# A change to a kernel

A Trainium2 kernel in raw Bass. Each change is traced through the code before it is run; then its result is given, and at the end why.

## The inputs

The reference program's inputs, by name, type and shape:

~~~text
x: float32 [16, 128, 128]
ctx_1024: float32 [16, 120, 128]
L0_attn_wq_c: float32 [128]
L0_attn_wq_b: float32 [128]
L0_attn_wk_c: float32 [128]
L0_attn_wk_b: float32 [128]
L0_attn_wv_c: float32 [128]
L0_attn_wv_b: float32 [128]
L0_attn_wo_c: float32 [128]
L0_attn_wo_b: float32 [128]
L0_xattn_w_sim: float32 [384]
L0_xattn_b_sim: float32 [1]
L0_xattn_W_qv: float32 [512, 128]
L0_xattn_b_qv: float32 [128]
L0_ffn_gate_w: float32 [8, 128]
L0_ffn_gate_b: float32 [8]
L0_ffn_w1: float32 [8, 128, 512]
L0_ffn_b1: float32 [8, 512]
L0_ffn_w3: float32 [8, 128, 512]
L0_ffn_b3: float32 [8, 512]
L0_ffn_w2: float32 [8, 256, 128]
L0_ffn_b2: float32 [8, 128]
L0_ffn_sw1: float32 [128, 512]
L0_ffn_sb1: float32 [512]
L0_ffn_sw3: float32 [128, 512]
L0_ffn_sb3: float32 [512]
L0_ffn_sw2: float32 [256, 128]
L0_ffn_sb2: float32 [128]
~~~

## The kernel

This version passes the check below. Parts that the changes do not touch are left out, as marked.

~~~python
from contextlib import ExitStack
import numpy as np
import concourse.bass as bass
from concourse import mybir
F32 = mybir.dt.float32
F32R = mybir.dt.float32r
BF16 = mybir.dt.bfloat16
I32 = mybir.dt.int32
ALU = mybir.AluOpType
ACT = mybir.ActivationFunctionType
AX = mybir.AxisListType
P = 128
B = 16
D = 128
NC = 120
NC1 = NC + 1
H, HD = 16, 8
E = 8
I2, I = 512, 256
G4 = 4
NG = B // G4
U = 4
HG = H // U
RQ = 3 * HD
RM = RQ + 2
SCALE = float(HD) ** -0.5
EPS = 1e-5
ALPHA, LIMIT = 1.702, 7.0
BIG = 1e30
SG = 2
NA = B - G4 * SG
NR = (2 * B * P + E * (P - 1)) // P
NE = (2 * (NG - 1) * G4 * P - E * (P - 1)) // P
NT = NR + NA
BROWS = ((E + 1) * I2 // P, (E + 1) * I2 // P, (E + 1) * D // P)
LEAD = 7
GROUP_STEPS = {-4: 0, -2: 1, 2: 2}
SPILL_SLOTS = (-1, 3)
FIRST_SLOT, LAST_SLOT = -G4 * U - 4, 72
EARLY = (7,)
MIDDLE = (5, 6)
PREP_SLOT = -11
X_SLOTS = {-7: 1, 1: 2, 9: 3}
BIAS_SLOTS = {7: 0, 11: 1, 15: 2}
SHARED_SLOT, SHARED_SLOTS, SHARED_DOWN = 25, 20, 9
PAD_LOAD = 11
LAST_ROUTING = {6: (0,), 7: (1,), 8: (2,), 9: (3,), 10: (4, 5), 11: (6,), 12: (7,), 13: (8,)}
LAST_COUNT, LAST_TILES = 11, 14
LAST_SCATTER = {3: (0, 1), 4: (2,), 5: (3,), 6: (4, 5), 7: (6,), 8: (7,)}
RING, XRING = 4, 8
XW = D + 2
CAP = B * P + P
DUMMY = E * CAP
TOKENS = B * P
SMALL = 10
LATE_COUNT, COUNT_STEP = 7, 13
ROUTE_STEPS = 10
UP_SLOTS = {**{15 + 4 * e: e for e in range(E - 2)}, 67: E - 2, 68: E - 1}
DOWN_SLOTS = {17 + 4 * k: (2 * k, 2 * k + 1) for k in range(E // 2)}
ROUTE_SLOT = 25
FFN_SLOT = 67
EARLY_TILES = ROUTE_SLOT + G4 * U * (NG - 2) + ROUTE_STEPS - 1
def decoder_layer(nc, x, ctx_1024, wq_c, wq_b, wk_c, wk_b, wv_c, wv_b, wo_c, wo_b, w_sim, b_sim, W_qv, b_qv,
                  gate_w, gate_b, w1, b1, w3, b3, w2, b2, sw1, sb1, sw3, sb3, sw2, sb2, out):
    circ_scr = nc.dram_tensor("circ_scr", (4, 2 * D), F32)
    bias_scr = nc.dram_tensor("bias_scr", (3, sum(BROWS), P), BF16)
    parts_scr = nc.dram_tensor("parts_scr", (NG, 2, H, 3, HD, G4 * P), F32)
    xs = nc.dram_tensor("xs", (DUMMY + P, XW), F32)
    ys = nc.dram_tensor("ys", (2 * TOKENS, D), F32)
    ctx = ExitStack()
    with ctx:
        def sb(name, shape, dt=F32):
            return ctx.enter_context(nc.sbuf_tensor(name, shape, dt))
        def ps(name, shape):
            return ctx.enter_context(nc.psum_tensor(name, shape, F32))
        def sem(name):
            return ctx.enter_context(nc.semaphore(name))
        ident = sb("ident", [P, P])
        before = sb("before", [P, P])
        ones = sb("ones", [P, P])
# ... lines 81 to 93 left out
        bo_row = sb("bo_row", [P, D])
        bqv_row = sb("bqv_row", [P, D])
        gateb_row = sb("gateb_row", [P, E])
        ctx_sb = sb("ctx_sb", [NC1, B, D])
        wqv = sb("wqv", [P, 4, D])
        wsim = sb("wsim", [P, 3])
        bsim = sb("bsim", [P, 1])
# ... lines 101 to 112 left out
        X = sb("X", [P, B, D])
        X2 = sb("X2", [P, B, XW])
        X2T = sb("X2T", [P, 2, P])
        XT = sb("XT", [P, 2, G4 * P])
# ... lines 117 to 122 left out
        Vz = sb("Vz", [P, 2, HG, U, 32])
        PT = sb("PT", [P, 4, HG * P])
        negmax = sb("negmax", [P, 2, H])
        max_pad = sb("max_pad", [P, P], F32R)
        max_parts = max_pad[:, 0:2 * H].rearrange("p (k h) -> p k h", k=2)
        ident_r = sb("ident_r", [P, P], F32R)
        maxT = sb("maxT", [2 * H, 2, P])
        inv_den = sb("inv_den", [P, 2, P])
        attnT = sb("attnT", [P, 2, P])
        XB = sb("XB", [P, 2, D])
        R = sb("R", [P, 2, D])
        stats = sb("stats", [P, 2, 6])
        meanvar = sb("meanvar", [P, 2, 2])
        vareps = sb("vareps", [P, 2])
        rstd = sb("rstd", [P, 2])
        stats2 = sb("stats2", [P, 2, 6])
        meanvar2 = sb("meanvar2", [P, 2, 2])
        vareps2 = sb("vareps2", [P, 2])
        rstd2 = sb("rstd2", [P, 2])
        X1 = sb("X1", [P, 2, D])
        X1T = sb("X1T", [P, 2, P])
        X1B = sb("X1B", [P, 2, D])
        Aexp = sb("Aexp", [P, 2, NC])
        Asum = sb("Asum", [P, 2])
        Ainv = sb("Ainv", [P, 2])
        A = sb("A", [P, 2, NC1])
        AT = sb("AT", [NC1, 2, P])
        top = sb("top", [1, 2])
        batt = sb("batt", [P, 2, P])
        batt_sum = sb("batt_sum", [1, 2])
        batt_inv = sb("batt_inv", [P, 2])
        batt_col = sb("batt_col", [P, 2])
        hqT = sb("hqT", [P, 2, P])
        hq_x = sb("hq_x", [P, 2, P])
        hc = sb("hc", [P, 2])
        wx = sb("wx", [P, 2, D])
        logit = sb("logit", [P, B, E])
        rexp = sb("rexp", [P, G4, E])
        biased = sb("biased", [P, G4, E])
        cand = sb("cand", [P, G4, E])
        both = sb("both", [P, G4, E])
        pick = sb("pick", [P, 2, G4, E])
        picked_of = sb("picked_of", [P, 2, G4, E])
# ... lines 166 to 185 left out
        XR = sim_add[:].rearrange("p b j -> p (b j)")[:, 0:XRING * XW].rearrange("p (r x) -> p r x", r=XRING)
        XH = sb("XH", [P, 2, 3 * P])
# ... lines 188 to 196 left out
        YO = sim_rhs[:].rearrange("p b j -> p (b j)")[:, 0:RING * D].rearrange("p (r x) -> p r x", r=RING)
        Z = X
        Y = [t[:].bitcast(F32).rearrange("p k j (c n) -> p (k j c) n", n=D) for t in (Qst, Kst)]
# ... lines 200 to 209 left out
        pX = ps("pX", [P, 2, 512])
        s_x = [sem(f"s_x{g}") for g in range(NG)]
        s_circw = sem("s_circw")
        s_circ = sem("s_circ")
        s_small = sem("s_small")
        s_qkb = sem("s_qkb")
        s_ctx = sem("s_ctx")
# ... lines 217 to 233 left out
        s_out = sem("s_out")
        c_pool = sem("c_pool")
        c_ident = sem("c_ident")
        c_flip = sem("c_flip")
        circ_ps, circ_sb = sem("circ_ps"), sem("circ_sb")
        c_zero = sem("c_zero")
        c_kdiag = sem("c_kdiag")
        c_v = sem("c_v")
        c_pad = sem("c_pad")
        c_identr = sem("c_identr")
        c_bias = sem("c_bias")
        xT_ps, xT_sb = sem("xT_ps"), sem("xT_sb")
        qk_ps, hi_sb, lo_sb = sem("qk_ps"), sem("hi_sb"), sem("lo_sb")
        v_ps, v_sb = sem("v_ps"), sem("v_sb")
        xb_sb = sem("xb_sb")
        s_ps, max_sb = sem("s_ps"), sem("max_sb")
        mx_parts = sem("mx_parts")
        mxT_ps, mxT_sb = sem("mxT_ps"), sem("mxT_sb")
        sT_ps, p_sb, pv_ps = sem("sT_ps"), sem("p_sb"), sem("pv_ps")
        inv_sb, attn_sb = sem("inv_sb"), sem("attn_sb")
        o_ps, mv_sb, ve_sb, rs_sb, x1_sb = (sem(n) for n in ("o_ps", "mv_sb", "ve_sb", "rs_sb", "x1_sb"))
        x1T_ps, x1T_sb, x1b_sb = sem("x1T_ps"), sem("x1T_sb"), sem("x1b_sb")
        sim_ps, nm_sb, ae_sb, ai_sb, a_sb = (sem(n) for n in ("sim_ps", "nm_sb", "ae_sb", "ai_sb", "a_sb"))
        aT_ps, top_sb, be_sb, bi_sb, aT_sb = (sem(n) for n in ("aT_ps", "top_sb", "be_sb", "bi_sb", "aT_sb"))
        hq_ps, hq_sb, hqx_sb = sem("hq_ps"), sem("hq_sb"), sem("hqx_sb")
        hc_ps, hc_sb, wx_sb = sem("hc_ps"), sem("hc_sb"), sem("wx_sb")
        x2_ps, mv2_sb, ve2_sb, rs2_sb, x2_sb = (sem(n) for n in ("x2_ps", "mv2_sb", "ve2_sb", "rs2_sb", "x2_sb"))
        x2T_ps, x2T_sb = sem("x2T_ps"), sem("x2T_sb")
        gwT_ps, gwT_sb = sem("gwT_ps"), sem("gwT_sb")
        cT_ps, cT_sb, sr_sb = (sem(n) for n in ("cT_ps", "cT_sb", "sr_sb"))
        bias_step = sem("bias_step")
        lg_ps, lg_sb, rt, rlog_sb, rexp_sb, picked, cnt_ps, cnt_sb, slots_sb, tab_sb, pad_sb, marked = (
            sem(n) for n in ("lg_ps", "lg_sb", "rt", "rlog_sb", "rexp_sb", "picked", "cnt_ps", "cnt_sb", "slots_sb", "tab_sb", "pad_sb", "marked"))
        t_ps, xh_sb, a_ps, b_ps, up1_sb, prod_sb = (sem(n) for n in ("t_ps", "xh_sb", "a_ps", "b_ps", "up1_sb", "prod_sb"))
        g_sb, lin_gate_sb, th_sb, h_sb, y_ps, y_sb = (sem(n) for n in ("g_sb", "lin_gate_sb", "th_sb", "h_sb", "y_ps", "y_sb"))
        f1_sb, f3_sb, fs_sb, fm_sb, fv_sb, fr_sb, fo_sb, fo2_sb = (
            sem(n) for n in ("f1_sb", "f3_sb", "fs_sb", "fm_sb", "fv_sb", "fr_sb", "fo_sb", "fo2_sb"))
        block = ctx.enter_context(nc.Block())
        def chain_steps(n):
            t, j = n // U, n % U
            found = [(t - 2, 4 + j)] + ([(t - 3, 8)] if j == 0 else [])
            if j:
                found.append((t - 1, j))
            return [(b, k) for b, k in found if 0 <= b < B]
        def group_step(n):
            for g in range(NG):
                if n - G4 * U * (g - 1) in GROUP_STEPS:
                    return g, GROUP_STEPS[n - G4 * U * (g - 1)]
            return None
        def count_step(g):
            return COUNT_STEP if g < NG - 2 else LATE_COUNT
        def scatter_slot(g):
            return G4 * U * g + ROUTE_SLOT + count_step(g) + 3
        def scatters(g, n):
            i = n - scatter_slot(g)
            if g == NG - 2 and i >= G4:
                return [k for k in (2 * i - G4, 2 * i - G4 + 1) if k < 2 * G4]
            return [i] if 0 <= i < 2 * G4 else []
        def logit_bank(b):
            return pM[:, 0:E] if b < B - 2 else pX[:, b % 2, 0:E]
        def count_bank(g):
            return pM[:, 0:2 * G4 * E] if g < NG - 1 else pX[:, 1, 0:2 * G4 * E]
        def sum_bank(b):
            g, c = divmod(b, G4)
            if g == NG - 1 and c >= 2:
                return pT[:, 0, (c - 2) * D:(c - 1) * D]
            return (pX, pS)[g // 2][:, g % 2, c * D:(c + 1) * D]
        def sum_pieces(g):
            first = g * G4
            if g < NG - 1:
                return [((pX, pS)[g // 2][:, g % 2, :], slice(first, first + G4))]
            return [(pS[:, 1, 0:2 * D], slice(first, first + 2)), (pT[:, 0, 0:2 * D], slice(first + 2, first + G4))]
        def shared_batch(pos):
            return G4 * SG + pos
        def shared_use(n):
            g, i = divmod(n - SHARED_SLOT, SHARED_SLOTS)
            if not 0 <= g < SG or i % 2 or i == 16:
                return None
            return (g, 8) if i == 2 * SHARED_DOWN else (g, i // 2)
        def x2T(b):
            return x2_of[b // G4][:, qcols(b)] if b < G4 * SG else X2T[:, b % 2, :]
        def scat_sem(g):
            return s_scat_last if g == NG - 1 else s_scat
        def qcols(b):
            return slice((b % G4) * P, (b % G4 + 1) * P)
        @block.sync
        def _(sp):
# ... lines 321 to 323 left out
            def load_x(g):
                sp.dma_start(X[:, G4 * g:G4 * g + G4, :], x[G4 * g:G4 * g + G4].rearrange("b s d -> s b d")).then_inc(s_x[g], 16)
# ... lines 326 to 332 left out
            small = [(bv_row[:], bass.AP(wv_b.tensor, 0, [[0, P], [1, D]])), (bo_row[:], bass.AP(wo_b.tensor, 0, [[0, P], [1, D]])),
                     (bqv_row[:], bass.AP(b_qv.tensor, 0, [[0, P], [1, D]])), (gateb_row[:], bass.AP(gate_b.tensor, 0, [[0, P], [1, E]])),
                     (wqv[:], W_qv.rearrange("(k p) n -> p k n", p=P)),
                     (bsim[0:1, :], b_sim.rearrange("(p o) -> p o", o=1)), (gw_sb[:], gate_w)]
            small += [(wsim[:, k:k + 1], w_sim[k * P:(k + 1) * P].rearrange("(p o) -> p o", o=1)) for k in range(3)]
            for to, src in small:
                sp.dma_start(to, src).then_inc(s_small, 16)
            def spill(g, i):
                sp.wait_ge(lo_sb, 2 * g + i + 1)
                for r, part in enumerate(((0, 0, 1), (0, 1, 0))[i]):
                    sp.dma_start(parts_scr.ap()[g, i, :, r], (qk_hi, qk_lo)[part][:, i, :].bitcast(F32)).then_inc(s_parts[i], 16)
            def parts_of(b, i, hg, batches=1):
                return parts_scr.ap()[b // G4, i, U * hg:U * (hg + 1), :, :, (b % G4) * P:(b % G4 + batches) * P].rearrange(
                    "h r d n -> (r d) h n")
            def q_stack(h):
                if h == 0:
                    sp.wait_ge(c_pool, 1)
                if h >= 2:
                    sp.wait_ge(s_ps, 2 * U * (h - 1))
                sp.wait_ge(s_parts[0], 48 * (h // 2 + 1))
                for hg in range(HG):
                    sp.dma_start(Qst[32 * hg:32 * hg + RQ, h % 2, :, :].bitcast(F32),
                                 parts_of(2 * h, 0, hg, 2)).then_inc(s_qst[h % 2], 16)
            def k_stack(h):
                if h >= 2:
                    sp.wait_ge(sT_ps, 2 * U * (h - 1))
                sp.wait_ge(s_parts[1], 48 * (h // 2 + 1))
                for hg in range(HG):
                    sp.dma_start(Kst[32 * hg:32 * hg + RQ, h % 2, :, :].bitcast(F32),
                                 parts_of(2 * h, 1, hg, 2)).then_inc(s_kst[h % 2], 16)
            def k_diag(b):
                if b == 0:
                    sp.wait_ge(c_kdiag, 1)
                if b >= 2:
                    sp.wait_ge(s_ps, U * (b - 1))
                sp.wait_ge(s_parts[1], 48 * (b // G4 + 1))
                for hg in range(HG):
                    sp.dma_start(Kdiag[32 * hg:32 * hg + RQ, b % 2, :, hg, :].bitcast(F32),
                                 parts_of(b, 1, hg)).then_inc(s_kdiag[b % 2], 16)
            def q_diag(b):
                if b == 0:
                    sp.wait_ge(c_pool, 2)
                if b >= 2:
                    sp.wait_ge(sT_ps, U * (b - 1))
                sp.wait_ge(s_parts[0], 48 * (b // G4 + 1))
                for hg in range(HG):
                    sp.dma_start(Qdiag[32 * hg:32 * hg + RQ, b % 2, :, hg, :].bitcast(F32),
                                 parts_of(b, 0, hg)).then_inc(s_qdiag[b % 2], 16)
            def max_rows(b):
                sp.wait_ge(mxT_sb, b + 1)
                if b >= 2:
                    sp.wait_ge(sT_ps, U * (b - 1))
                for part in range(2):
                    sp.dma_start(Qdiag[RQ + part:RQ + part + 1, b % 2, :, :, :].rearrange("p j g n -> p (j g) n").bitcast(F32),
                                 maxT[H * part:H * (part + 1), b % 2, :]).then_inc(s_maxrow[b % 2], 16)
            def up_weights(e, done):
                a, c = (w1[e], w3[e]) if e < E else (sw1, sw3)
                sp.dma_start(W1[:, e * I2:(e + 1) * I2], a).then_inc(done, 16)
                sp.dma_start(W3[:, e * I2:(e + 1) * I2], c).then_inc(done, 16)
            def down_weights(e, done):
                sp.dma_start(W2[:, e * I:(e + 1) * I].rearrange("p (k n) -> p k n", k=2),
                             (w2[e] if e < E else sw2).rearrange("(k p) n -> p k n", p=P)).then_inc(done, 16)
            def load(r):
                row = sp.value_load(row_of[0:1, bass.ds(r, 1)], min_val=0, max_val=DUMMY)
                if r >= XRING:
                    q = r - XRING
                    sp.wait_ge(t_ps, NA + q + 1)
                    sp.wait_ge(s_ysc[q % RING], 16 * (q // RING + 1))
                sp.dma_start(XR[:, r % XRING, :], xs.ap()[bass.ds(row, P), :]).then_inc(s_load[r % XRING], 16)
# ... lines 402 to 478 left out
        def _(pool):
            pool.memset(bsim[:], 0.0).then_inc(c_zero, 1)
            pool.memset(ident[:], 0.0).then_inc(c_ident, 1)
            pool.memset(ctx_sb[0:1], 0.0).then_inc(c_pad, 1)
            pool.memset(flip, 0.0).then_inc(c_flip, 1)
            pool.memset(ones[:], 1.0)
            pool.memset(pad_row[:], 0.0).then_inc(c_zero, 1)
            pool.wait_ge(c_ident, 1)
            pool.affine_select(out=ident[:], in_=ident[:], compare_op=ALU.not_equal, fill=1.0, base=0,
                               pattern=[[-1, P]], channel_multiplier=1).then_inc(c_ident, 1)
            pool.wait_ge(c_flip, 1)
            pool.affine_select(out=flip, in_=flip, compare_op=ALU.not_equal, fill=1.0, base=1 - P,
# ... lines 491 to 522 left out
            def root(ag, ve, rs, mv, out_ve, out_rs, b):
                p = b % 2
                pool.wait_ge(ag, 2 * (b + 1))
                pool.tensor_scalar(out_ve[:, p:p + 1], mv[:, p, 1:2], EPS, None, ALU.add).then_inc(ve, 1)
                pool.wait_ge(ve, b + 1)
                pool.tensor_tensor(out_rs[:, p:p + 1], out_ve[:, p:p + 1], neg_half[:], ALU.pow).then_inc(rs, 1)
            def mark(g, k):
                if k == 0:
                    pool.wait_ge(slots_sb, g + 1)
                    pool.wait_ge(x2_sb, G4 * (g + 1))
                else:
                    pool.wait_ge(scat_sem(g), 16 * G4 * (2 * g + 1 if g < NG - 1 else 1))
                rows = X2[:, g * G4:(g + 1) * G4, :]
                pool.tensor_copy(rows[:, :, D:D + 1].rearrange("p b o -> p (b o)").bitcast(I32), dest[:, k, g * G4:(g + 1) * G4])
                pool.tensor_copy(rows[:, :, D + 1:D + 2].rearrange("p b o -> p (b o)"),
                                 weight[:, k, g * G4:(g + 1) * G4]).then_inc(marked, 1)
                pool.wait_ge(marked, 2 * g + k + 1)
            def scatter(g, i):
                k, b = i // G4, g * G4 + i % G4
                if i % G4 == 0:
                    mark(g, k)
                pool.indirect_dma_start(xs.ap(), bass.IndirectOffsetOnAxis(ap=slot[:, k, b:b + 1], axis=0),
                                        X2[:, b, :], None).then_inc(scat_sem(g), 16)
            def add_shared(g):
                if g < SG:
                    pool.wait_ge(f_out, 9 * (g + 1))
                else:
                    pool.wait_ge(y_sb, G4 * (g - SG + 1))
                pool.tensor_tensor(Z[:, g * G4:(g + 1) * G4, :], Z[:, g * G4:(g + 1) * G4, :], X2[:, g * G4:(g + 1) * G4, 0:D],
                                   ALU.add).then_inc(f1_sb, 1)
            for n in range(FIRST_SLOT, LAST_SLOT + 1):
                for b, k in chain_steps(n):
                    p = b % 2
                    if k == 1:
                        root(mv_sb, ve_sb, rs_sb, meanvar, vareps, rstd, b)
                    elif k == 2:
                        pool.wait_ge(x1_sb, b + 1)
                        if b >= 2:
                            pool.wait_ge(x2_ps, b - 1)
                        pool.tensor_tensor(X1B[:, p, :], X1[:, p, :], bqv_row[:], ALU.add).then_inc(x1b_sb, 1)
                    elif k == 5:
                        pool.wait_ge(hq_sb, b + 1)
                        pool.tensor_tensor(hq_x[:, p, :], X1T[:, p, :], hqT[:, p, :], ALU.mult).then_inc(hqx_sb, 1)
                    elif k == 7:
                        root(mv2_sb, ve2_sb, rs2_sb, meanvar2, vareps2, rstd2, b)
                for g in range(NG - 1):
                    for i in scatters(g, n):
                        scatter(g, i)
                if n % U == 0 and 0 <= n // U < B:
                    b = n // U
                    if b == 0:
                        pool.wait_ge(s_small, 16 * SMALL)
                    if b % G4 == 0:
                        pool.wait_ge(s_x[b // G4], 16)
                    if b >= 2:
                        pool.wait_ge(o_ps, b - 1)
                    pool.tensor_tensor(XB[:, b % 2, :], X[:, b, :], bo_row[:], ALU.add).then_inc(xb_sb, 1)
                for g in range(SG):
                    if n == SHARED_SLOT + SHARED_SLOTS * g + 2 * SHARED_DOWN + 4:
                        add_shared(g)
                if n == 24:
                    pool.wait_ge(s_biasf, 96)
                    pool.tensor_copy(bparts[:, 0, :], bias_f[:]).then_inc(bias_step, 1)
                    for part in (1, 2):
                        pool.wait_ge(bias_step, 2 * part - 1)
                        pool.tensor_tensor(bias_f[:], bias_f[:], bparts[:, part - 1, :], ALU.subtract).then_inc(bias_step, 1)
                        pool.wait_ge(bias_step, 2 * part)
                        pool.tensor_copy(bparts[:, part, :], bias_f[:]).then_inc(bias_step, 1)
            def place(i):
                pool.wait_ge(y_sb, NA + 1 + i)
                pool.indirect_dma_start(ys.ap(), bass.IndirectOffsetOnAxis(ap=XR[:, i % XRING, D:D + 1].bitcast(I32), axis=0),
                                        YO[:, i % RING, :], None, bounds_check=2 * TOKENS - 1,
                                        oob_is_err=False).then_inc(s_ysc[i % RING], 16)
            for g in range(SG, NG):
                add_shared(g)
# ... lines 598 to 613 left out
        def _(act):
            def context(q):
                act.wait_ge(cT_ps, q + 1)
                act.wait_ge(sr_sb, q + 1)
                act.activation(sim_add[:, 4 * q:4 * q + 4, :], pX[:, q % 2, 0:4 * NC1].rearrange("p (b j) -> p b j", b=4)[:, :, 1:NC1],
                               ACT.Identity, bias=bsim[:], scale=wsim[:, 1:2]).then_inc(cT_sb, 1)
# ... lines 620 to 634 left out
            def exps(u):
                act.wait_ge(sT_ps, u + 1)
                if u >= 3:
                    act.wait_ge(pv_ps, u - 2)
                act.activation(PT[:, u % 3, :], pT[:, 0, :], ACT.Exp, scale=SCALE).then_inc(p_sb, 1)
            def chain(b, k):
                p = b % 2
                if k == 2:
                    act.wait_ge(x1T_ps, b + 1)
                    act.copy(X1T[:, p, :], pX[:, p, 0:P]).then_inc(x1T_sb, 1)
                elif k == 3:
                    act.wait_ge(nm_sb, b + 1)
# ... lines 647 to 685 left out
            def copy_logits(b):
                act.wait_ge(lg_ps, b + 1)
                act.copy(logit[:, b, :], logit_bank(b)).then_inc(lg_sb, 1)
            def front(n):
# ... lines 690 to 709 left out
                if shared_use(n - 1):
                    shared_up(*shared_use(n - 1))
            def tile(m, p, i, first=False, tanh=True, up=True, y=True):
                act.wait_ge(t_ps, m + 2)
                if first:
# ... lines 715 to 731 left out
            def tile_static(m):
                tile(m, m % 2, m - 2 - NA, first=m < 2, tanh=1 <= m <= NT, up=0 <= m < NT, y=m >= 2)
            def route_exp(g):
                act.wait_ge(rlog_sb, g + 1)
                act.activation(rexp[:], logit[:, g * G4:(g + 1) * G4, :], ACT.Exp).then_inc(rexp_sb, 1)
            act.wait_ge(c_ident, 2)
            act.copy(ident_r[:], ident[:]).then_inc(c_identr, 1)
            for n in range(FIRST_SLOT, LAST_SLOT + 1):
                if n == PREP_SLOT:
# ... lines 741 to 762 left out
        def _(dve):
            def context(q):
                dve.wait_ge(cT_ps, q + 1)
                dve.tensor_scalar(sim_rhs[:, 4 * q:4 * q + 4, :], pX[:, q % 2, 0:4 * NC1].rearrange("p (b j) -> p b j", b=4)[:, :, 1:NC1],
                                  wsim[:, 2:3], wsim[:, 0:1], ALU.mult, ALU.add).then_inc(sr_sb, 1)
            def group(g, k):
                if k:
                    i = k - 1
                    dve.wait_ge(hi_sb, 2 * g + i + 1)
                    dve.scalar_tensor_tensor(out=qk_lo[:, i, :], in0=pM[:], scalar=qk_bias[:, i:i + 1],
                                             in1=qk_hi[:, i, :].bitcast(F32), op0=ALU.add, op1=ALU.subtract).then_inc(lo_sb, 1)
            def values(b):
                dve.wait_ge(v_ps, b + 1)
                if b == 0:
                    dve.wait_ge(c_v, 1)
                if b >= 2:
                    dve.wait_ge(pv_ps, U * (b - 1))
                to = bass.AP(Vz, (b % 2) * HG * U * 32, [[2 * HG * U * 32, P], [U * 32, HG], [32 + HD, U], [1, HD]])
                dve.tensor_tensor(to, pM[:, 0:D].rearrange("p (g j d) -> p g j d", g=HG, j=U),
                                  bv_row[:].rearrange("p (g j d) -> p g j d", g=HG, j=U), ALU.add).then_inc(v_sb, 1)
            def row_max(u):
# ... lines 784 to 788 left out
                if j == U - 1:
# ... lines 790 to 796 left out
                    dve.tensor_tensor(max_parts[:, 1, :], negmax[:, b % 2, :], max_parts[:, 0, :].bitcast(F32),
                                      ALU.subtract).then_inc(mx_parts, 1)
            def denominators(b):
                dve.wait_ge(pv_ps, U * (b + 1))
                dve.reciprocal(inv_den[:, b % 2, :], pO[:, P:2 * P]).then_inc(inv_sb, 1)
            def attention_out(b):
                p = b % 2
                dve.wait_ge(inv_sb, b + 1)
                dve.tensor_tensor(attnT[:, p, :], pO[:, 0:P], inv_den[:, p, :], ALU.mult).then_inc(attn_sb, 1)
            def norm_stats(b, st, mv, s_src, s_mv):
                p = b % 2
                dve.wait_ge(s_src, b + 1)
                dve.bn_stats(st[:, p, :], pX[:, p, 0:D]).then_inc(s_mv, 1)
                dve.wait_ge(s_mv, 2 * b + 1)
                dve.bn_aggr(mv[:, p, :], st[:, p, :]).then_inc(s_mv, 1)
            def chain_a(b, k):
                p = b % 2
                if k == 1:
                    norm_stats(b, stats, meanvar, o_ps, mv_sb)
                elif k == 3:
                    dve.wait_ge(sim_ps, b + 1)
                    dve.tensor_reduce(out=A[:, p, 0:1], in_=pX[:, p, 0:NC], axis=AX.X, op=ALU.max,
                                      negate=True).then_inc(nm_sb, 1)
                elif k == 4:
                    dve.wait_ge(aT_ps, b + 1)
                    dve.tensor_reduce(out=top[:, p:p + 1], in_=pX[0:1, p, 0:P], axis=AX.X, op=ALU.min).then_inc(top_sb, 1)
                elif k == 6:
                    dve.wait_ge(hc_sb, b + 1)
                    dve.scalar_tensor_tensor(out=wx[:, p, :], in0=wqv[:, 3, :], scalar=hc[:, p:p + 1], in1=wqv[:, 0, :],
                                             op0=ALU.mult, op1=ALU.add).then_inc(wx_sb, 1)
                elif k == 7:
                    norm_stats(b, stats2, meanvar2, x2_ps, mv2_sb)
            def chain_b(b, k):
                p = b % 2
                if k == 1:
                    dve.wait_ge(rs_sb, b + 1)
                    dve.tensor_scalar(X1[:, p, :], pX[:, p, 0:D], meanvar[:, p, 0:1], rstd[:, p:p + 1], ALU.subtract,
                                      ALU.mult).then_inc(x1_sb, 1)
                elif k == 3:
                    dve.wait_ge(ae_sb, b + 1)
                    dve.reciprocal(Ainv[:, p:p + 1], Asum[:, p:p + 1]).then_inc(ai_sb, 1)
                    dve.wait_ge(ai_sb, b + 1)
                    dve.tensor_scalar(A[:, p, 1:NC1], Aexp[:, p, :], Ainv[:, p:p + 1], None, ALU.mult).then_inc(a_sb, 1)
                elif k == 7:
                    dve.wait_ge(rs2_sb, b + 1)
                    dve.tensor_scalar(X2[:, b, 0:D], pX[:, p, 0:D], meanvar2[:, p, 0:1], rstd2[:, p:p + 1], ALU.subtract,
                                      ALU.mult).then_inc(x2_sb, 1)
            def front(n):
                steps = chain_steps(n)
# ... lines 846 to 886 left out
            def shared_hidden(g, i):
                c, step = i // 4, i % 4
                done = 9 * g + i
                if i < 8 and step == 3:
                    dve.wait_ge(f_th, 2 * g + c + 1)
                    dve.scalar_tensor_tensor(out=lin_g, in0=hidT[c], scalar=1.0, in1=lin_g, op0=ALU.add,
                                             op1=ALU.mult).then_inc(f_lin, 1)
                    dve.wait_ge(f_out, done + 1)
                    dve.tensor_scalar(lin_l, lin_l, LIMIT, -LIMIT, ALU.min, ALU.max).then_inc(f_lin, 1)
                    dve.wait_ge(f_lin, 2 * (2 * g + c + 1))
                    dve.scalar_tensor_tensor(out=hidT[c], in0=lin_l, scalar=1.0, in1=lin_g, op0=ALU.add,
                                             op1=ALU.mult).then_inc(f_hid, 1)
# ... lines 899 to 912 left out
            def link(ins):
                steps_done[0] += 1
                ins.then_inc(rt, 1)
                dve.wait_ge(rt, steps_done[0])
            def over_e(t):
                return t[:].rearrange("p (b o) -> p b o", o=1).to_broadcast([P, G4, E])
            def of_e(t):
                return bass.AP(t, 0, [[E, P], [0, G4], [1, E]])
            def over_k(t):
                return bass.AP(t, 0, [[G4 * E, P], [0, 2], [E, G4], [1, E]])
            def largest(g):
                dve.wait_ge(lg_sb, G4 * (g + 1))
                if g:
                    dve.wait_ge(rexp_sb, g)
                here = logit[:, g * G4:(g + 1) * G4, :]
                link(dve.tensor_reduce(out=rtop[:], in_=here, axis=AX.X, op=ALU.max))
                dve.tensor_tensor(here, here, over_e(rtop), ALU.subtract).then_inc(rlog_sb, 1)
            def choose_a(src):
                link(dve.tensor_reduce(out=rtop[:], in_=src[:], axis=AX.X, op=ALU.max))
                link(dve.tensor_tensor(cand[:], src[:], over_e(rtop), ALU.is_ge))
                link(dve.tensor_tensor(cand[:], cand[:], of_e(iota8), ALU.mult))
            def choose_b(k):
                link(dve.tensor_reduce(out=rtop[:], in_=cand[:], axis=AX.X, op=ALU.min))
                link(dve.tensor_tensor(pick[:, k], of_e(iota8), over_e(rtop), ALU.is_equal))
            def softmax_and_bias(g):
                dve.wait_ge(rexp_sb, g + 1)
                link(dve.tensor_reduce(out=rtop[:], in_=rexp[:], axis=AX.X, op=ALU.add))
                link(dve.reciprocal(rinv[:], rtop[:]))
                link(dve.tensor_tensor(biased[:], rexp[:], over_e(rinv), ALU.mult))
                link(dve.tensor_tensor(biased[:], biased[:], of_e(gateb_row), ALU.add))
            def weights(g):
                link(dve.tensor_tensor(picked_of[:], pick[:], over_k(rexp), ALU.mult))
                link(dve.tensor_reduce(out=weight_f[:], in_=picked_of[:], axis=AX.X, op=ALU.add))
                link(dve.scalar_tensor_tensor(out=weight[:, :, g * G4:(g + 1) * G4], in0=weight_f[:], scalar=0.5,
                                              in1=bass.AP(rinv, 0, [[G4, P], [0, 2], [1, G4]]), op0=ALU.mult, op1=ALU.mult))
            def first_rows(g):
                bank = count_bank(g).rearrange("p (k b e) -> p k b e", k=2, b=G4)
                link(dve.tensor_copy(first_row[:, 0, :], region[:] if g == 0 else first_row[:, G4, :]))
                dve.wait_ge(cnt_ps, g + 1)
                for c in range(G4):
                    link(dve.tensor_tensor(first_row[:, c + 1, :], first_row[:, c, :], bank[:, 1, c, :], ALU.add))
                dve.tensor_tensor(cand[:], bank[:, 0], first_row[:, 0:G4, :], ALU.add).then_inc(cnt_sb, 1)
            def choice_rows(g):
                dve.wait_ge(cnt_sb, g + 1)
                link(dve.tensor_tensor(picked_of[:], pick[:], over_k(cand), ALU.mult))
                link(dve.tensor_reduce(out=slot_f[:], in_=picked_of[:], axis=AX.X, op=ALU.add))
                dve.tensor_copy(slot[:, :, g * G4:(g + 1) * G4], slot_f[:]).then_inc(slots_sb, 1)
            def padding_rows():
                dve.tensor_copy(pad_start[:], first_row[0:1, G4, :]).then_inc(pad_sb, 1)
            def round_tiles(half):
                link(dve.tensor_tensor(total[:], first_row[:, G4, :], region[:], ALU.subtract))
                link(dve.tensor_scalar(tiles[:], total[:], 1.0 / P, half, ALU.mult, ALU.add))
                link(dve.tensor_scalar(tiles[:], tiles[:], float(3 << 22), None, ALU.add))
                link(dve.tensor_scalar(tiles[:], tiles[:], float(3 << 22), None, ALU.subtract))
            def first_tiles():
                link(dve.tensor_tensor_scan(tiles_cum[:], ones[:, 0:E], tiles[:], 0.0, ALU.mult, ALU.add))
                link(dve.tensor_tensor(total[:], tiles_cum[:], tiles[:], ALU.subtract))
                link(dve.memset(start[:, E:E + 1], float(DUMMY)))
                link(dve.scalar_tensor_tensor(out=start[:, 0:E], in0=total[:], scalar=float(-P), in1=region[:], op0=ALU.mult, op1=ALU.add))
            def early_tiles():
                round_tiles(-(P - 1) / (2.0 * P))
                first_tiles()
                link(dve.tensor_scalar(used[:], total[:], -1.0, float(NE), ALU.mult, ALU.add))
                link(dve.tensor_tensor(used[:], used[:], tiles[:], ALU.min))
                link(dve.tensor_scalar(used[:], used[:], 0.0, None, ALU.max))
                link(dve.tensor_tensor(step[:], start[:, 1:E + 1], start[:, 0:E], ALU.subtract))
            def late_counts():
                round_tiles((P - 1) / (2.0 * P))
                link(dve.tensor_tensor(tiles[:], tiles[:], used[:], ALU.subtract))
            def late_tiles():
                first_tiles()
                link(dve.scalar_tensor_tensor(out=start[:, 0:E], in0=used[:], scalar=float(P), in1=start[:, 0:E], op0=ALU.mult, op1=ALU.add))
                link(dve.tensor_tensor(step[:], start[:, 1:E + 1], start[:, 0:E], ALU.subtract))
            def tile_experts(first, n):
                link(dve.tensor_tensor(past[:, 0:n], iota_t[:, 0:n].rearrange("p (t o) -> p t o", o=1).to_broadcast([1, n, E]),
                                       bass.AP(tiles_cum, 0, [[E, 1], [0, n], [1, E]]), ALU.is_ge))
                link(dve.tensor_reduce(out=tab_f[:, 0:n], in_=past[:, 0:n], axis=AX.X, op=ALU.add))
                link(dve.tensor_scalar(expert_of[:, NA + first:NA + first + n], tab_f[:, 0:n], float(E - 1), None, ALU.min))
            def tile_rows(first, n):
                link(dve.tensor_tensor(past_step[:, 0:n], past[:, 0:n], bass.AP(step, 0, [[E, 1], [0, n], [1, E]]), ALU.mult))
                link(dve.tensor_reduce(out=row_f[:, 0:n], in_=past_step[:, 0:n], axis=AX.X, op=ALU.add))
                link(dve.scalar_tensor_tensor(out=row_f[:, 0:n], in0=row_f[:, 0:n], scalar=start[0:1, 0:1], in1=iota_rows[:, 0:n],
                                              op0=ALU.add, op1=ALU.add))
                dve.tensor_scalar(row_of[:, first:first + n], row_f[:, 0:n], float(DUMMY), None, ALU.min).then_inc(tab_sb, 1)
# ... lines 997 to 1018 left out
            def final_stats(g):
                dve.wait_ge(f3_sb, g + 1)
                for c in range(G4):
                    dve.bn_stats(stats3[:, g * G4 + c, :], sum_bank(g * G4 + c)).then_inc(fs_sb, 1)
                for c in range(G4):
                    dve.wait_ge(fs_sb, g * G4 + c + 1)
                    dve.bn_aggr(meanvar3[:, g * G4 + c, :], stats3[:, g * G4 + c, :]).then_inc(fm_sb, 1)
# ... lines 1026 to 1029 left out
            for n in range(FIRST_SLOT, LAST_SLOT + 1):
                if n == PREP_SLOT:
                    dve.wait_ge(s_small, 16 * SMALL)
                    for q in range(4):
                        context(q)
# ... lines 1035 to 1072 left out
        def _(pe):
            issued = {"qk": 0, "v": 0, "x": 0, "m": 0, "l": 0, "c": 0}
            def projections_free():
                for s, k in ((xT_sb, "x"), (lo_sb, "qk"), (v_sb, "v"), (mxT_sb, "m"), (lg_sb, "l"), (cnt_sb, "c")):
                    if issued[k]:
                        pe.wait_ge(s, issued[k])
            def group(g, k):
                projections_free()
                if k == 0:
                    pe.wait_ge(s_x[g], 16)
                    pe.wait_ge(c_ident, 2)
                    for c in range(G4):
                        mm = pe.transpose(pM[:, c * P:(c + 1) * P], X[:, g * G4 + c, :], ident[:])
                    mm.then_inc(xT_ps, 1)
                    issued["x"] += 1
# ... lines 1088 to 1096 left out
            def values(b):
                projections_free()
                pe.matmul(pM[:, 0:D], XT[:, (b // G4) % 2, qcols(b)], circ[:, 2, :], start=True, stop=True).then_inc(v_ps, 1)
                issued["v"] += 1
            def scores(u):
                b, j = u // U, u % U
                pe.wait_ge(s_qst[(b // 2) % 2], HG * 16 * (b // 4 + 1))
                pe.wait_ge(s_kdiag[b % 2], HG * 16 * (b // 2 + 1))
                if u >= 2:
                    pe.wait_ge(max_sb, u - 1)
                pe.matmul(pS[:, u % 2, :], Qst[:, (b // 2) % 2, j, (b % 2) * P:(b % 2 + 1) * P],
                          Kdiag[:, b % 2, j, :, :], start=True, stop=True).then_inc(s_ps, 1)
            def scores_less_max(u):
                b, j = u // U, u % U
                pe.wait_ge(s_kst[(b // 2) % 2], HG * 16 * (b // 4 + 1))
                pe.wait_ge(s_qdiag[b % 2], HG * 16 * (b // 2 + 1))
                pe.wait_ge(s_maxrow[b % 2], 2 * 16 * (b // 2 + 1))
                if u >= 1:
                    pe.wait_ge(p_sb, u)
                pe.matmul(pT[:, 0, :], Kst[:, (b // 2) % 2, j, (b % 2) * P:(b % 2 + 1) * P],
                          Qdiag[:, b % 2, j, :, :], start=True, stop=True).then_inc(sT_ps, 1)
            def weighted_values(u):
# ... lines 1119 to 1129 left out
                for hg in range(HG):
                    mm = pe.matmul(pO[32 * hg:32 * hg + 32, P:2 * P], head_ones[:, j, :], PT[:, u % 3, hg * P:(hg + 1) * P],
                                   start=False, stop=(j == U - 1), skip_group_check=True)
                mm.then_inc(pv_ps, 1)
            def max_transposes(b):
                projections_free()
                pe.wait_ge(mx_parts, 2 * (b + 1))
                if b == 0:
                    pe.wait_ge(c_identr, 1)
                pe.matmul(pM[:, 0:P], max_pad[:], ident_r[:], start=True, stop=True).then_inc(mxT_ps, 1)
                issued["m"] += 1
            def logits(b):
                pe.wait_ge(x2T_sb, b + 1)
                if b < B - 2:
                    projections_free()
                    issued["l"] += 1
                pe.matmul(logit_bank(b), x2T(b), gwT[:], start=True, stop=True).then_inc(lg_ps, 1)
            def counts(g):
                pe.wait_ge(picked, g + 1)
                if g < NG - 1:
                    projections_free()
                    issued["c"] += 1
                else:
                    pe.wait_ge(lg_sb, B)
                picks = both[:].rearrange("p b e -> p (b e)")
                pe.matmul(count_bank(g)[:, 0:G4 * E], before[:], picks, start=True, stop=True)
                pe.matmul(count_bank(g)[:, G4 * E:2 * G4 * E], ones[:], picks, start=True, stop=True).then_inc(cnt_ps, 1)
            def chain(b, k):
                p = b % 2
                if k == 1:
# ... lines 1160 to 1163 left out
                    pe.wait_ge(xb_sb, b + 1)
                    pe.matmul(pX[:, p, 0:D], ident[:], XB[:, p, :], start=True, stop=False)
                    pe.wait_ge(attn_sb, b + 1)
                    pe.matmul(pX[:, p, 0:D], attnT[:, p, :], circ[:, 3, :], start=False, stop=True).then_inc(o_ps, 1)
                elif k == 2:
                    pe.wait_ge(x1_sb, b + 1)
                    pe.transpose(pX[:, p, 0:P], X1[:, p, :], ident[:]).then_inc(x1T_ps, 1)
                elif k == 3:
                    pe.wait_ge(x1T_sb, b + 1)
                    pe.wait_ge(sr_sb, 4)
                    pe.matmul(pX[:, p, 0:NC], X1T[:, p, :], sim_rhs[:, b, :], start=True, stop=False)
                    pe.matmul(pX[:, p, 0:NC], ones[:], sim_add[:, b, :], start=False, stop=True).then_inc(sim_ps, 1)
                elif k == 4:
                    pe.wait_ge(a_sb, b + 1)
                    pe.transpose(pX[0:NC1, p, 0:P], A[:, p, :], ident[:]).then_inc(aT_ps, 1)
                elif k == 5:
                    pe.wait_ge(aT_sb, b + 1)
                    pe.wait_ge(s_ctx, 16)
                    pe.matmul(pX[:, p, 0:P], ctx_sb[:, b, :], AT[:, p, :], start=True, stop=True)
                    pe.wait_ge(bi_sb, b + 1)
                    pe.matmul(pX[:, p, P:P + 1], batt[:, p, :], batt_inv[:, p:p + 1], start=True, stop=True).then_inc(hq_ps, 1)
                elif k == 6:
                    pe.wait_ge(hq_sb, b + 1)
                    pe.matmul(pX[:, p, 0:1], X1[:, p, :], batt_col[:, p:p + 1], start=True, stop=True).then_inc(hc_ps, 1)
                elif k == 7:
                    pe.wait_ge(hc_sb, b + 1)
                    pe.wait_ge(x1b_sb, b + 1)
                    pe.matmul(pX[:, p, 0:D], ident[:], X1B[:, p, :], start=True, stop=False)
                    pe.wait_ge(wx_sb, b + 1)
                    pe.wait_ge(hqx_sb, b + 1)
                    pe.matmul(pX[:, p, 0:D], X1T[:, p, :], wx[:, p, :], start=False, stop=False)
                    pe.matmul(pX[:, p, 0:D], hqT[:, p, :], wqv[:, 1, :], start=False, stop=False)
                    pe.matmul(pX[:, p, 0:D], hq_x[:, p, :], wqv[:, 2, :], start=False, stop=True).then_inc(x2_ps, 1)
                elif k == 8:
                    pe.wait_ge(x2_sb, b + 1)
                    pe.transpose(pX[:, p, 0:P], X2[:, b, 0:D], ident[:]).then_inc(x2T_ps, 1)
            def front(n):
                steps = chain_steps(n)
                if group_step(n) and group_step(n)[1] == 0:
                    group(*group_step(n))
                if 0 <= n + LEAD < U * B:
                    scores(n + LEAD)
                if n >= -3 and n % U == 1 and (n + 3) // U < B:
                    max_transposes((n + 3) // U)
                for b, k in steps:
                    if k in EARLY:
                        chain(b, k)
                if 0 <= n < U * B:
                    scores_less_max(n)
# ... lines 1213 to 1232 left out
            def shared(g, i):
# ... lines 1234 to 1239 left out
                if i == 8:
# ... lines 1241 to 1244 left out
                    for c in range(G4):
                        here = pT[:, 1, c * D:(c + 1) * D]
                        for k in range(2):
                            pe.matmul(here, hidT[k][:, c * P:(c + 1) * P], W2[:, E * I + k * D:E * I + (k + 1) * D], start=(k == 0),
                                      stop=False)
                        mm = pe.matmul(here, bias_rows[:, 2, :], bias3[:, E * D:(E + 1) * D], start=False, stop=True)
                    mm.then_inc(f_ps, 1)
                else:
# ... lines 1253 to 1256 left out
            def tile(m, p, rows, loaded, e_up, e_y, hidden=True, up=True, y=True):
# ... lines 1258 to 1263 left out
                if hidden:
                    for k in range(2):
                        mm = pe.transpose(pO[:, k * P:(k + 1) * P], hid[:, p, k * P:(k + 1) * P], ident[:])
                if rows is not None:
                    mm = pe.transpose(pO[:, 2 * P:3 * P], rows, ident[:])
                mm.then_inc(t_ps, 1)
                def product(bank, W, k, done, free):
                    if m >= 2:
                        pe.wait_ge(free, m - 1)
                    pe.matmul(bank, XH[:, 1 - p, 2 * P:3 * P], W[:, bass.ds(e_up * I2, I2)], start=True, stop=False)
                    pe.matmul(bank, bias_rows[:, k, :], bias3[:, bass.ds(e_up * I2, I2)], start=False,
                              stop=True).then_inc(done, 1)
                if up:
                    product(pS[:, p, :], W1, 0, a_ps, up1_sb)
                if y:
# ... lines 1279 to 1281 left out
                    for k in range(2):
                        pe.matmul(pM[:, 0:D], XH[:, p, k * P:(k + 1) * P], W2[:, bass.ds(e_y * I + k * D, D)],
                                  start=(k == 0), stop=False)
                    pe.matmul(pM[:, 0:D], bias_rows[:, 2, :], bias3[:, bass.ds(e_y * D, D)], start=False,
                              stop=True).then_inc(y_ps, 1)
                if up:
                    product(pT[:, p, :], W3, 1, b_ps, prod_sb)
            def expert(i):
                return pe.value_load(expert_of[0:1, bass.ds(i, 1)], min_val=0, max_val=E)
            def tile_static(m, e_up=E, e_y=E):
                rows, loaded = None, None
                if NA <= m + 1 < NA + NR:
                    rows, loaded = XR[:, (m + 1 - NA) % XRING, 0:D], m + 1 - NA
                elif m + 1 < NT:
                    rows = X2[:, shared_batch(m + 1), 0:D]
                tile(m, m % 2, rows, loaded, e_up, e_y, hidden=m >= 2, up=0 <= m < NT, y=m >= 2)
            for n in range(FIRST_SLOT, LAST_SLOT + 1):
                if n == PREP_SLOT:
                    pe.wait_ge(s_small, 16 * SMALL)
                    pe.transpose(pX[:, 1, 0:E], gw_sb[:], ident[0:E, 0:E]).then_inc(gwT_ps, 1)
                    pe.wait_ge(c_pad, 1)
                    pe.wait_ge(s_ctx, 16)
                    for q in range(4):
# ... lines 1305 to 1308 left out
                        for c in range(4):
                            mm = pe.transpose(pX[:, q % 2, c * NC1:(c + 1) * NC1], ctx_sb[:, 4 * q + c, :], ident[0:NC1, 0:NC1])
                        mm.then_inc(cT_ps, 1)
                front(n)
# ... lines 1313 to 1338 left out
            for g in range(NG):
                pe.wait_ge(f1_sb, g + 1)
                for bank, here in sum_pieces(g):
                    pe.matmul(bank, ident[:], Z[:, here, :], start=True, stop=False)
            for _ in range(10):
                pe.matmul(pT[:, 1, 0:D], ones[:], ones[:], start=True, stop=True)
            for g in range(NG):
                pe.wait_ge(s_y[g], 32)
                for bank, here in sum_pieces(g):
                    pe.matmul(bank, ident[:], Y[0][:, here, :], start=False, stop=False)
                    mm = pe.matmul(bank, ident[:], Y[1][:, here, :], start=False, stop=True)
                mm.then_inc(f3_sb, 1)
_INS = ["x", "ctx_1024", "L0_attn_wq_c", "L0_attn_wq_b", "L0_attn_wk_c", "L0_attn_wk_b", "L0_attn_wv_c", "L0_attn_wv_b",
# ... lines 1352 to 1354 left out
def kernel(**inputs):
    import concourse.bacc as _bacc
    from concourse.bass_utils import run_bass_kernel_spmd as _run
    nc = _bacc.Bacc("TRN2", target_bir_lowering=False, num_devices=1)
    arrays, args = {}, []
    for name in _INS:
        a = np.ascontiguousarray(inputs[name])
        arrays[f"in_{name}"] = a
        args.append(nc.dram_tensor(f"in_{name}", a.shape, mybir.dt.from_np(a.dtype), kind="ExternalInput").ap())
    args.append(nc.dram_tensor("out_0", (B, P, D), F32, kind="ExternalOutput").ap())
# ... lines 1365 to 1368 left out
~~~

## The check

Each version is built for the chip and then run in the instruction-level simulator with its race detector on. The run must end, and the outputs must be finite and agree with the reference within bounds. A version can fail by a data race, a semaphore race, a deadlock, NaN or inf, wrong values, a read of memory that it has not written, or a refusal by the build. The simulator fills memory that was never written with NaN and refuses most reads of bytes that still belong to an earlier tile. The race detector takes semaphore waits and drains, with what follows from them, as order. Queue order serves between TensorE's matmuls and transposes, except in the row-tile case below; on another engine it does not order a compute instruction's write after an earlier compute instruction's read, whatever the distance. It also counts as data races, when nothing orders them, two engines on one PSUM bank and 32-partition quadrant, reads included; two matmuls from different row tiles of one tiling mode into one bank and quadrant; and two Pool instructions in which different Q7 cores both read or both write the same 16 partitions, the cores being counted from each operand's start partition. A wait on an engine's compute instruction covers its earlier compute instructions. Most reads of SBUF or PSUM bytes last written under another tensor's name are refused, padding included.

## Change 1, to the kernel above

~~~diff
--- before.py
+++ after.py
@@ -141,7 +141,9 @@
         rstd2 = sb("rstd2", [P, 2])
         X1 = sb("X1", [P, 2, D])
         X1T = sb("X1T", [P, 2, P])
-        X1B = sb("X1B", [P, 2, D])
+        ones_b = sb("ones_b", [P, P], BF16)
+        bqv_part = sb("bqv_part", [P, D], BF16)
+        bqv3 = sb("bqv3", [P, D], BF16)
         Aexp = sb("Aexp", [P, 2, NC])
         Asum = sb("Asum", [P, 2])
         Ainv = sb("Ainv", [P, 2])
@@ -252,7 +254,8 @@
         sT_ps, p_sb, pv_ps = sem("sT_ps"), sem("p_sb"), sem("pv_ps")
         inv_sb, attn_sb = sem("inv_sb"), sem("attn_sb")
         o_ps, mv_sb, ve_sb, rs_sb, x1_sb = (sem(n) for n in ("o_ps", "mv_sb", "ve_sb", "rs_sb", "x1_sb"))
-        x1T_ps, x1T_sb, x1b_sb = sem("x1T_ps"), sem("x1T_sb"), sem("x1b_sb")
+        x1T_ps, x1T_sb = sem("x1T_ps"), sem("x1T_sb")
+        wqv_id, bqv_step = sem("wqv_id"), sem("bqv_step")
         sim_ps, nm_sb, ae_sb, ai_sb, a_sb = (sem(n) for n in ("sim_ps", "nm_sb", "ae_sb", "ai_sb", "a_sb"))
         aT_ps, top_sb, be_sb, bi_sb, aT_sb = (sem(n) for n in ("aT_ps", "top_sb", "be_sb", "bi_sb", "aT_sb"))
         hq_ps, hq_sb, hqx_sb = sem("hq_ps"), sem("hq_sb"), sem("hqx_sb")
@@ -555,16 +558,31 @@
                     p = b % 2
                     if k == 1:
                         root(mv_sb, ve_sb, rs_sb, meanvar, vareps, rstd, b)
-                    elif k == 2:
-                        pool.wait_ge(x1_sb, b + 1)
-                        if b >= 2:
-                            pool.wait_ge(x2_ps, b - 1)
-                        pool.tensor_tensor(X1B[:, p, :], X1[:, p, :], bqv_row[:], ALU.add).then_inc(x1b_sb, 1)
                     elif k == 5:
                         pool.wait_ge(hq_sb, b + 1)
                         pool.tensor_tensor(hq_x[:, p, :], X1T[:, p, :], hqT[:, p, :], ALU.mult).then_inc(hqx_sb, 1)
                     elif k == 7:
                         root(mv2_sb, ve2_sb, rs2_sb, meanvar2, vareps2, rstd2, b)
+                if n == 1:
+                    pool.wait_ge(s_small, 16 * SMALL)
+                    pool.wait_ge(c_ident, 2)
+                    pool.tensor_tensor(wqv[:, 0, :], wqv[:, 0, :], ident[:], ALU.add).then_inc(wqv_id, 1)
+                    pool.memset(ones_b[:], 1.0)
+                    pool.memset(bqv3[:], 0.0).then_inc(bqv_step, 1)
+                    pool.wait_ge(bqv_step, 1)
+                    pool.tensor_copy(bqv3[0:1], bqv_row[0:1]).then_inc(bqv_step, 1)
+                    pool.wait_ge(bqv_step, 2)
+                    pool.tensor_copy(bqv_part[:], bqv_row[:]).then_inc(bqv_step, 1)
+                    pool.wait_ge(bqv_step, 3)
+                    pool.tensor_tensor(bqv_row[:], bqv_row[:], bqv_part[:], ALU.subtract).then_inc(bqv_step, 1)
+                    pool.wait_ge(bqv_step, 4)
+                    pool.tensor_copy(bqv3[32:33], bqv_row[32:33]).then_inc(bqv_step, 1)
+                    pool.wait_ge(bqv_step, 5)
+                    pool.tensor_copy(bqv_part[:], bqv_row[:]).then_inc(bqv_step, 1)
+                    pool.wait_ge(bqv_step, 6)
+                    pool.tensor_tensor(bqv_row[:], bqv_row[:], bqv_part[:], ALU.subtract).then_inc(bqv_step, 1)
+                    pool.wait_ge(bqv_step, 7)
+                    pool.tensor_copy(bqv3[64:65], bqv_row[64:65]).then_inc(bqv_step, 1)
                 for g in range(NG - 1):
                     for i in scatters(g, n):
                         scatter(g, i)
@@ -821,6 +839,8 @@
                     dve.wait_ge(aT_ps, b + 1)
                     dve.tensor_reduce(out=top[:, p:p + 1], in_=pX[0:1, p, 0:P], axis=AX.X, op=ALU.min).then_inc(top_sb, 1)
                 elif k == 6:
+                    if b == 0:
+                        dve.wait_ge(wqv_id, 1)
                     dve.wait_ge(hc_sb, b + 1)
                     dve.scalar_tensor_tensor(out=wx[:, p, :], in0=wqv[:, 3, :], scalar=hc[:, p:p + 1], in1=wqv[:, 0, :],
                                              op0=ALU.mult, op1=ALU.add).then_inc(wx_sb, 1)
@@ -1187,8 +1207,9 @@
                     pe.matmul(pX[:, p, 0:1], X1[:, p, :], batt_col[:, p:p + 1], start=True, stop=True).then_inc(hc_ps, 1)
                 elif k == 7:
                     pe.wait_ge(hc_sb, b + 1)
-                    pe.wait_ge(x1b_sb, b + 1)
-                    pe.matmul(pX[:, p, 0:D], ident[:], X1B[:, p, :], start=True, stop=False)
+                    if b == 0:
+                        pe.wait_ge(bqv_step, 8)
+                    pe.matmul(pX[:, p, 0:D], ones_b[:], bqv3[:], start=True, stop=False)
                     pe.wait_ge(wx_sb, b + 1)
                     pe.wait_ge(hqx_sb, b + 1)
                     pe.matmul(pX[:, p, 0:D], X1T[:, p, :], wx[:, p, :], start=False, stop=False)
~~~

### Trace

1. The hunks, in order.
- Hunk 1: drops `X1B` (fp32, [128, 2, 128]); adds `ones_b`, `bqv_part`, `bqv3`, each bf16 [128, 128].
- Hunk 2: drops semaphore `x1b_sb`; adds `wqv_id`, `bqv_step`.
- Hunk 3 (Pool): removes the `k == 2` branch with its waits on `x1_sb` and `x2_ps`. Adds a block at `n == 1` that rewrites `wqv[:, 0, :]`, fills `ones_b` and `bqv3`, and rewrites `bqv_row`.
- Hunk 4 (DVE): `wait_ge(wqv_id, 1)` at `k == 6`, `b == 0`.
- Hunk 5 (PE): the first matmul of `k == 7` becomes `ones_b[:]` by `bqv3[:]` into `pX[:, p, 0:D]`, behind `wait_ge(bqv_step, 8)` at `b == 0`.

2. Space and names. Removed 2 × 128 × 4 = 1024 bytes per partition; added 3 × 256 = 768. One more semaphore net. The diff removes every printed use of `X1B` and `x1b_sb`. The other uses of `wqv` and `bqv_row` would lie in lines left out, and none is assumed.

3. Values. The old group began with `ident.T @ X1B = X1 + bqv_row`. The next matmul is `X1T.T @ wx = X1 @ wx`, with `wx = wqv[:, 3] * hc + wqv[:, 0]`. Adding `ident` to `wqv[:, 0, :]` adds `X1 @ I = X1`. The new first matmul gives, in every output row, the sum of `bqv3` over partitions: row 0 + row 32 + row 64.
- Row 0 = bf16(b), copied before any subtraction.
- Row 32 = bf16(b − bf16(b)), after the first subtract.
- Row 64 = bf16 of the second residual.
`bqv_row` is loaded with partition step 0, so all partitions hold the same b. The sum matches b to about 24 bits, and the arithmetic is equivalent.

4. Counting `bqv_step`. Increments: `memset(bqv3)` 1, copy to row 0 gives 2, copy to `bqv_part` 3, subtract 4, copy to row 32 gives 5, copy to `bqv_part` 6, subtract 7, copy to row 64 gives 8. Pool waits for 1 to 7 before each following instruction, so each value has a single possible source. PE waits for 8, the last increment. The read of `bqv_row[0:1]` is closed against the first subtract by waits 2 and 3; the second write of `bqv_part` follows the subtract that read it through waits 4 and 5.

5. Slots. `chain_steps(n)` yields `(t - 2, 4 + j)`. For `b = 0`, `t = 2`: `k = 6` at `n = 10` and `k = 7` at `n = 11`. The Pool block runs at `n = 1`. At `n = 1`, `t = 0`, the candidates have `b = -2` and `b = -1`, so Pool has no chain step there. Its waits are `s_small ≥ 160`, already passed at `n = 0` for `b == 0`, and `c_ident ≥ 2`, raised by its own `affine_select`. `small` has 7 + 3 = 10 entries, equal to `SMALL`. Nothing in the block depends on PE or DVE, which rules out a cycle.

6. `wqv[:, 0, :]`. The DMA write is covered by `s_small ≥ 160`. The printed reader is DVE at `k == 6`, behind `wait_ge(wqv_id, 1)` for `b = 0`; for `b = 7` and `b = 15` the same wait lies earlier on the DVE queue. PE reads only `wqv[:, 1, :]` and `wqv[:, 2, :]`, other bytes. `ident` is only read here, after `c_ident ≥ 2`.

7. `ones_b` has no increment of its own. Is the PE read ordered after its memset? The check states that a wait on an engine's compute instruction covers its earlier compute instructions, and `wait_ge(bqv_step, 8)` waits on a later Pool compute instruction. The same wait covers the zero fill of `bqv3`, so all 128 partitions of both operands are written under their own names before the first read.

8. The removed waits.
- `x2_ps ≥ b − 1` guarded only the reuse of `X1B[:, p]`, which is gone.
- Does the next write of `X1[:, p]` or `X1T[:, p]` (batch `b + 2`) still follow its readers? PE reads `X1` at `k == 2` and `k == 6` of `b`. For `b = 0`: `k == 6` is at `n = 10`, and `k == 1` of `b = 2` is at `t = 3`, `n = 13`, later on the PE queue. The DVE write waits `rs_sb ≥ 3`, from `mv_sb ≥ 6`, from `o_ps ≥ 3`, which covers PE's earlier instructions. For `b = 13`: `n = 62` against `n = 65`, the same chain.
- Pool's read of `X1T` at `k == 5` has `hq_sb ≥ b + 1`, which it had before and which follows PE's wait on `x1T_sb`; the removed `x1_sb` wait did not carry it.
- PE's write to bank `p` at `k == 7` keeps `wait_ge(hc_sb, b + 1)` in front of it. The lost `x1b_sb` wait implied only `x1_sb ≥ b + 1`, which PE itself waits for at `k == 2`.

9. Q7 cores. The GPSIMD page of the Trainium skill warns that consecutive Pool instructions are no barrier between cores, and the check counts two Pool instructions in which different cores both read or both write the same 16 partitions when nothing orders them, cores counted from each operand's start. The copies on `[32:33]` and `[64:65]` use core 0 on partitions that a full instruction gives to cores 2 and 4. Which neighbours are unordered?
- Copy to row 32: preceded by `wait_ge(bqv_step, 4)`, followed by `wait_ge(bqv_step, 5)`. Ordered both ways.
- Copy to row 64: preceded by `wait_ge(bqv_step, 7)`; no Pool wait follows it directly.
- Following Pool work: `scatter_slot(0) = 25 + 7 + 3 = 35`, so no scatter yet. At `n = 2, 3` there is no chain step. At `n = 4`, `b = 1`: `tensor_tensor(XB[:, 1, :], X[:, 1, :], bo_row[:])` with no wait (`b % G4 ≠ 0`, `b < 2`). At `n = 5`, `root` for `b = 0` reads `meanvar` and writes `vareps`.
- In the `n = 4` instruction core 4 reads and writes partitions 64 to 79, while core 0 may still be on partition 64 in the copy. The bytes differ: `XB`, `X`, `bo_row` against `bqv3`, `bqv_row`. The rule is worded on partitions, though: different cores both reading or both writing the same 16 partitions, with no mention of tensor or bytes.
- Order between the two: no Pool wait on `bqv_step ≥ 8` is printed. The first waits that lead back to it pass through PE at `n = 11`. No wait at all lies between the copy and the `n = 4` add.
So core 0 writing partition 64 and core 4 writing partitions 64 to 79 are unordered, and likewise their reads. The printed Pool instructions of the passing code all start at partition 0, where the count matches ownership; lines 491 to 522 are left out.

10. Legality. Both new matmul operands are bf16 in SBUF, the output is 128 fp32 columns of one bank, and `start=True` is on the first matmul. The Pool operands are all in SBUF, and the single-row copies start at 0, 32 and 64. On mixing a bf16 matmul with fp32 matmuls in one accumulation group the Trainium skill does not say; this stays a small open risk of refusal.

11. Weighing. Values, counts, first writes and the removed waits all close. The open item is step 9: `tensor_copy(bqv3[64:65], bqv_row[64:65])` and the `XB` add at `n = 4` have no semaphore between them on any schedule, and they put different cores on partitions 64 to 79. The forecast is a data race reported between these two Pool instructions. If the detector also requires overlapping bytes, the pair is harmless and the version would pass.

Verdict before the run: it fails with a data race (chance of passing: 35 in 100).

### Result

The version failed with a data race.

~~~text
RaceCondition: Serialization hazard (Pool instruction with Q7 core 0 reading SBUF partitions 64-79 then Pool instruction with Q7 core 4 reading SBUF partitions 64-79): the earlier instruction is Pool instruction #50 and engine Pool is only synchronized with Pool instructions through #49 when the current instruction issues; two Q7 cores both reading, or both writing, the same 16 SBUF partitions at the same time can corrupt data and hang the Pool engine (seen on trn2 hardware). Make the Pool engine wait for the earlier instruction's completion before it issues the current one.
Earlier instruction:
I-1314 :  PL TensorCopy wait:S[bqv_step]>=7 out=[dt.bfloat16@bqv3_set+8192:[[128, 1], [1, 128]]] in=[dt.float32@bqv_row_set+8192:[[128, 1], [1, 128]]]  update:S[bqv_step]++1
Current instruction:
I-1315 :  PL TensorTensor out=[dt.float32@XB_set+128:[[256, 128], [1, 128]]] in=[dt.float32@X_set+128:[[2048, 128], [1, 128]], dt.float32@bo_row_set:[[128, 128], [1, 128]]] op=AluOpType.add  update:S[xb_sb]++1
~~~

## Trying a fix

Step 9 found it: Pool #50 is the `bqv3[64:65]` copy, whose `bqv_step` increment brings 8; the message's current instruction is the batch 1 `XB` add. Cores 0 and 4 both read partitions 64-79. A Pool wait for 8 after the copy orders every later Pool instruction.

~~~diff
--- before.py
+++ after.py
@@ -584,4 +584,5 @@
                     pool.wait_ge(bqv_step, 7)
                     pool.tensor_copy(bqv3[64:65], bqv_row[64:65]).then_inc(bqv_step, 1)
+                    pool.wait_ge(bqv_step, 8)
                 for g in range(NG - 1):
                     for i in scatters(g, n):
~~~

The eighth increment belongs to the copy itself, so the wait can be met and closes both the read and the write pairing. The row 32 copy already has waits 4 and 5 around it. No count or space changes, and PE still sees 8. The remaining risk is a second fault behind the first: a left-out use of `wqv[:, 0, :]` or `bqv_row`, or the values of the mixed bf16 and fp32 group. Chance of passing: 87 in 100.

The patched version passed the check.

The run confirms that one Pool wait closes the reported pair and that no second fault hid behind it in the simulator; the patched version was not run on a chip. The patch cures the fault: it gives up only the overlap of the last copy with Pool's next instruction and keeps the whole change. The risks that the forecast left open, left-out uses and the mixed group's values, brought no failure.

## Why change 1 failed

The rule comes from the message and the check: two Pool instructions in which different Q7 cores both read, or both write, the same 16 partitions need a wait or an explicit drain between them, whatever bytes they touch there.

Before the change the `XB` add already stood there without a wait, but the Pool instructions printed around it start at partition 0, where each core keeps its own partitions. The message says that the pattern can corrupt data and hang Pool on trn2.

The trace in hindsight. Step 9 decided it, and its finding holds. Three statements are false, without effect. Step 9 gives `scatter_slot(0)` as 25 + 7 + 3 = 35; `count_step(0)` is `COUNT_STEP`, 13, since 0 < `NG - 2`, so the slot is 41. Step 9 also says that the first waits leading back to the copy pass through PE at `n = 11`; at `n = 5` `root` already waits for `ve_sb`, raised by a later Pool instruction, which covers the copy, but only after the `XB` add. Step 8 says that the `x1b_sb` wait "implied only `x1_sb ≥ b + 1`"; for `b >= 2` it also implied `x2_ps ≥ b − 1`, PE's own increment.

The doubt of step 11 is settled: the message pairs reads of different tensors, so overlapping bytes are not required. The doubt of step 10 is settled for the build and the simulator: the patched version keeps the bf16 matmul in the fp32 group and passes. Steps 2, 6 and 8 rested partly on left-out lines.

To carry over. When a change adds a Pool instruction with an operand that does not start at partition 0, count the Q7 cores of its operands from their start partitions. Compare it with the Pool instructions before and after it: where different cores both read, or both write, the same 16 partitions, in any tensor, Pool must wait for the earlier instruction's completion, or drain, before it issues the later one. A wait by another engine on the last increment of the chain does not by itself order Pool's own next instruction.
